# A change to a kernel

A Trainium2 kernel in raw Bass. Each change is traced through the code before it is run; then its result is given, and at the end why.

## The inputs

From the reference program:

~~~python
kernel_name = 'mk_flamingo_gated_d2_seqx_r8_78e6f4'
~~~

The reference program's inputs, by name, type and shape:

~~~text
x: float32 [8, 256, 128]
ctx_1024: float32 [8, 1601, 128]
fside_Bx16xSxS2_0: float32 [8, 16, 256, 1601]
fside_SxS2_0: float32 [256, 1601]
_lenS2: int32 [8]
mask_BxS2_bf0: bool [8, 1601]
g_xattn: float32 [2]
g_ffn: float32 [2]
L0_xattn_Wq: float32 [128, 128]
L0_xattn_bq: float32 [128]
L0_xattn_Wk: float32 [128, 128]
L0_xattn_bk: float32 [128]
L0_xattn_Wv: float32 [128, 128]
L0_xattn_bv: float32 [128]
L0_xattn_Wo: float32 [128, 128]
L0_xattn_bo: float32 [128]
L0_ffn_Wg: float32 [128, 8]
L0_ffn_W1: float32 [8, 128, 256]
L0_ffn_W2: float32 [8, 256, 128]
L1_xattn_ln_g: float32 [128]
L1_xattn_ln_b: float32 [128]
L1_xattn_Wq: float32 [128, 1024]
L1_xattn_bq: float32 [1024]
L1_xattn_Wk: float32 [128, 1024]
L1_xattn_bk: float32 [1024]
L1_xattn_Wv: float32 [128, 1024]
L1_xattn_bv: float32 [1024]
L1_xattn_Wo: float32 [1024, 128]
L1_xattn_bo: float32 [128]
L1_ffn_gate_weight: float32 [32, 128]
L1_ffn_e_score_correction_bias: float32 [32]
L1_ffn_experts_gate_up: float32 [32, 128, 128]
L1_ffn_experts_down: float32 [32, 128, 64]
L1_ffn_shared_gate_w: float32 [128, 128]
L1_ffn_shared_up_w: float32 [128, 128]
L1_ffn_shared_down_w: float32 [128, 128]
~~~

## The kernel

This version passes the check below. Parts that the changes do not touch are left out, as marked.

~~~python
from contextlib import ExitStack
import numpy as np
import concourse.bass as bass
import concourse.mybir as mybir
from concourse.alu_op_type import AluOpType as ALU
ACT = mybir.ActivationFunctionType
AX = mybir.AxisListType
F32 = mybir.dt.float32
F16 = mybir.dt.float16
I32 = mybir.dt.int32
U8 = mybir.dt.uint8
P = 128
B, T, E = 8, 256, 128
S = 1601
H = 16
TT = T // P
NT = B * TT
TOK = B * T
SC = -(-S // P)
FULL = S // P
# ... lines 21 to 35 left out
UB = H * TT
# ... lines 37 to 42 left out
def prime(nc, s):
    with nc.Block() as block:
        @block.sync
        def _(sp):
            for semaphore in s.to_prime:
                sp.sem_inc(semaphore[0], semaphore[1])
    s.to_prime.clear()
def ln_vector(nc, dve, m, s, src, dst, done_before):
    base = 6 * done_before
    for k in range(NT):
        ins = nc.vector.bn_stats(m.stats[:, k, :], src[:, k, :])
# ... lines 54 to 56 left out
        ins = nc.vector.bn_aggr(m.mv[:, k, :], m.stats[:, k, :])
# ... lines 58 to 63 left out
    for k in range(NT):
        ins = nc.vector.tensor_scalar(dst[:, k, :], src[:, k, :], m.mv[:, k, 0:1], m.rstd[:, k:k + 1],
# ... lines 66 to 71 left out
def block_load(nc, m, s, dram):
    with nc.Block() as block:
        @block.sync
        def _(sp):
            sp.dma_start(m.x[:, :, :], dram["x"].rearrange("b (t p) d -> p (b t) d", p=P)).then_inc(s.load, 16)
            for name in LOADED:
                getdst = m.loaded[name]
                sp.dma_start(getdst, m.source[name]).then_inc(s.load, 16)
            sp.wait_ge(s.load, 16 * (1 + len(LOADED)))
        @block.scalar
        def _(act):
            ln_scalar(nc, act, m, s, 0)
            act.wait_ge(s.load, 16 * (1 + len(LOADED)))
            nc.scalar.activation(m.gates[:, :], m.gates[:, :], ACT.Tanh).then_inc(s.tanh, 1)
            act.wait_ge(s.tanh, 1)
        @block.vector
        def _(dve):
            dve.wait_ge(s.load, 16 * (1 + len(LOADED)))
            ln_vector(nc, dve, m, s, m.x, m.xn, 0)
            nc.vector.memset(m.xn[:, NT:NT + TT, :], 0.0)
# ... lines 92 to 97 left out
VW = D0 + 1
HEADS = B * H
# ... lines 100 to 110 left out
SLOT_START = [sum(len(x) for x in SLOT_ORDER[:i]) for i in range(4)]
# ... lines 112 to 117 left out
def block_attention0(nc, m, s, dram):
    with ExitStack() as stack:
        def sb(name, shape, dt=F32):
            return stack.enter_context(nc.sbuf_tensor(name, shape, dt))
        w = Named()
        w.values = sb("a0_values", [P, B, SC, H, VW])
# ... lines 124 to 126 left out
        w.heads = sb("a0_heads", [P, NT, H, VW])
        w.kd = nc.dram_tensor("a0_kd", (B, AUG - 1, H, KW), F16, kind="Internal").ap()
        w.qd = nc.dram_tensor("a0_qd", (AUG, H, TOK), F16, kind="Internal").ap()
        w.md = nc.dram_tensor("a0_md", (4, T), F16, kind="Internal").ap()
# ... lines 131 to 135 left out
def tokens(v, tiles_first):
    return v.rearrange("e (b t p) -> e b p t", b=2, t=TT) if tiles_first else v.rearrange("e (b p t) -> e b p t", b=2, t=TT)
# ... lines 138 to 149 left out
def prepare0(nc, m, s, dram, w):
# ... lines 151 to 162 left out
    with ExitStack() as stack:
        def sb(name, shape, dt=F32):
            return stack.enter_context(nc.sbuf_tensor(name, shape, dt))
# ... lines 166 to 171 left out
        with nc.Block() as block:
            @block.sync
            def _(sp):
# ... lines 175 to 232 left out
            def _(pe):
# ... lines 234 to 271 left out
            def _(act):
                def take_context(nb, banks):
                    if nb >= 2:
                        act.wait_ge(kv_full, 4 + 8 * (nb - 1))
                    for q in banks:
                        act.wait_ge(t_full, 4 + 4 * nb + q + 1)
                        o, n = PIECE_AT[q], PIECE[q]
                        nc.scalar.copy(ctxT[:, nb % 2, o:o + n], m.psS[:, q * BANK:q * BANK + n]).then_inc(t_free[q], 1)
                def take_values(nb, banks):
                    for q in banks:
                        act.wait_ge(kv_full, 4 + 8 * nb + 4 + q + 1)
                        if q == 0:
                            nc.scalar.copy(w.values[0:REST, nb, FULL, :, 1:VW],
                                 w.banks[0][0:REST, 3 * P:4 * P].rearrange("p (h d) -> p h d", d=D0))
                        dst = w.values[:, nb, 0:FULL, :, :].rearrange("p (i j) h d -> p i j h d", j=4)[:, :, q, :, 1:VW]
                        nc.scalar.copy(dst, w.banks[q][:, 0:3 * P].rearrange("p (i h d) -> p i h d", h=H, d=D0)).then_inc(kv_free[q], 1)
# ... lines 288 to 295 left out
                for q in (0, 1):
                    act.wait_ge(t_full, q + 1)
                    nc.scalar.copy(tokens(xT[:, q * BANK:(q + 1) * BANK], False), tokens(m.psS[:, q * BANK:(q + 1) * BANK], True)).then_inc(t_free[q], 1)
                take_context(0, (0, 1))
                for q in range(4):
                    act.wait_ge(kv_free[q], 1)
                    nc.scalar.copy(qst[:, 0, q * BANK:(q + 1) * BANK], q32[:, q % 2, :]).then_inc(q_hi, 1)
# ... lines 303 to 309 left out
            def _(dve):
# ... lines 311 to 317 left out
                def take_values(nb, banks):
                    for q in banks:
                        dve.wait_ge(kv_full, 4 + 8 * nb + 4 + q + 1)
                        if q == 0:
                            nc.vector.tensor_copy(w.values[0:REST, nb, FULL, :, 1:VW],
                                 w.banks[0][0:REST, 3 * P:4 * P].rearrange("p (h d) -> p h d", d=D0))
                        dst = w.values[:, nb, 0:FULL, :, :].rearrange("p (i j) h d -> p i j h d", j=4)[:, :, q, :, 1:VW]
                        nc.vector.tensor_copy(dst, w.banks[q][:, 0:3 * P].rearrange("p (i h d) -> p i h d", h=H, d=D0)).then_inc(kv_free[q], 1)
# ... lines 326 to 334 left out
                def mask(r):
                    dst = w.mask_t[:, rounds[r][0]:rounds[r][-1] + 1, :]
                    dve.wait_ge(mask_loaded, 16 + 64 * (r + 1))
                    nc.vector.tensor_scalar(raw[:, :, :], raw[:, :, :], FAR, -FAR, ALU.min, ALU.max).then_inc(mask_step, 1)
                    dve.wait_ge(mask_step, 3 * r + 1)
                    nc.vector.tensor_copy(dst, raw[:, :, :]).then_inc(mask_step, 1)
                    dve.wait_ge(mask_step, 3 * r + 2)
                    nc.vector.scalar_tensor_tensor(dst, dst, lows[:, 0:1], raw[:, :, :], ALU.mult,
                                                   ALU.add).then_inc(mask_step, 1)
                for q in (2, 3):
                    dve.wait_ge(t_full, q + 1)
                    nc.vector.tensor_copy(tokens(xT[:, q * BANK:(q + 1) * BANK], False), tokens(m.psS[:, q * BANK:(q + 1) * BANK], True)).then_inc(t_free[q], 1)
                take_context(0, (2, 3))
                dve.wait_ge(bias_ready, 16)
                nc.vector.tensor_scalar(bq[:, :], bq[:, :], float(D0) ** -0.5, None, ALU.mult).then_inc(q_done, 1)
                dve.wait_ge(q_done, 1)
                for q in range(4):
                    dve.wait_ge(kv_full, q + 1)
                    if q >= 2:
                        dve.wait_ge(q_lo, q - 1)
                    nc.vector.tensor_scalar(q32[:, q % 2, :], w.banks[q][:, :], float(D0) ** -0.5, bq[:, 0:1],
                                            ALU.mult, ALU.add).then_inc(kv_free[q], 1)
                dve.wait_ge(cleared, 3)
                for nb in range(B):
                    if nb + 1 < B:
                        take_context(nb + 1, (2, 3))
                    keys(nb)
                    take_values(nb, (2, 3))
                    if nb == 0:
                        dve.wait_ge(pad_loaded, 16)
                        nc.vector.tensor_scalar(pad16[:, :], pad8[:, :], -1.0, None, ALU.mult).then_inc(padded, 1)
                    if 1 <= nb <= len(rounds):
                        mask(nb - 1)
            @block.gpsimd
            def _(pool):
                nc.gpsimd.memset(kst[:, :, :, PIECE[0]:BANK], 0.0).then_inc(cleared, 1)
                nc.gpsimd.memset(w.values[:, :, FULL, :, :], 0.0).then_inc(cleared, 1)
                pool.wait_ge(cleared, 2)
                nc.gpsimd.memset(w.values[0:REST, :, FULL, :, 0:1], 1.0)
                nc.gpsimd.memset(w.values[:, :, 0:FULL, :, 0:1], 1.0).then_inc(cleared, 1)
                nc.gpsimd.memset(w.keys[:, :, :], 0.0).then_inc(zeroed, 1)
                nc.gpsimd.memset(w.queries[:, :, :, :], 0.0).then_inc(zeroed, 1)
                for q in range(4):
                    pool.wait_ge(q_hi, q + 1)
                    nc.gpsimd.tensor_tensor(qst[:, 1, q * BANK:(q + 1) * BANK], q32[:, q % 2, :],
                                            qst[:, 0, q * BANK:(q + 1) * BANK], ALU.subtract).then_inc(q_lo, 1)
# ... lines 381 to 389 stand in the diff
        def sb(name, shape, dt=F32):
# ... lines 391 to 397 stand in the diff
        psA, psF, psO = [m.psT[0], m.psT[1]], m.psT[2][:, T:2 * T], [m.psT[2], m.psO]
# ... lines 399 to 416 stand in the diff
                sp.dma_start(mask[:, :, :, :], dram["attn_mask"]).then_inc(mask_loaded, 16)
                sp.dma_start(stackq[:, :], dram["stackq"]).then_inc(const_loaded, 16)
                sp.dma_start(fold[:, :], dram["fold0"]).then_inc(const_loaded, 16)
                for it in ITERATIONS:
                    g = it // 4 + 2
                    if it >= 0 and it % 4 < 2 and g < GROUPS0:
                        if g >= KEPT0:
                            last = 4 * (g - KEPT0) + 3
                            sp.wait_ge(b_full, 4 * last + 4)
                            sp.wait_ge(a_full, 8 * last + 8)
                            sp.wait_ge(max_stored[last % 2], 32 * (last // 2 + 1))
                            sp.wait_ge(max_stored[1 - last % 2], 32 * (last // 2 + 1))
                        if it % 4 == 0:
                            load_queries0(sp, w, g)
# ... lines 431 to 437 stand in the diff
                    buf, hh = place(n)
                    t, j = i // 4, i % 4
                    if i == 0 and n % 4 == 0:
                        pe.wait_ge(w.group_loaded[buf], GROUP_LOADS * (n // 4 // KEPT0 + 1))
                    p = 8 * n + i
                    if p >= 2:
                        pe.wait_ge(a_read, p - 1)
                    r, o = slice(64 * (j % 2), 64 * (j % 2) + 64), j // 2 * BANK
                    for q in range(4):
                        tokens = queries[r, buf, hh, :].rearrange("p (s t) -> p s t", t=TT)[:, 32 * q:32 * q + 32, t]
                        ins = nc.tensor.matmul(psA[i % 2][32 * q:32 * q + 32, 0:PIECE[j]], tokens,
                                               keys[r, 4 * buf + hh, o:o + PIECE[j]], start=True, stop=True,
                                               skip_group_check=True)
                    ins.then_inc(a_full, 1)
                def backward(n, sl):
                    buf, hh = place(n)
                    k = 4 * n + sl
                    if k >= 2:
                        pe.wait_ge(exp_done, k - 1)
                    region = 2 * BANK * (sl % 2)
                    chunks = [(x, bank, SLOT_BANKS[sl][bank][x]) for x in range(2) for bank in range(2)
                              if x < len(SLOT_BANKS[sl][bank])]
                    for x, bank, c in chunks:
                        r, o = slice(64 * bank, 64 * bank + 64), region + bank * BANK + x * T
                        for q in range(4):
                            nc.tensor.matmul(m.psS[32 * q:32 * q + 32, o:o + T], stackq[r, :],
                                             w.mask_t[r, c // 2 * 4 + q, :], start=(x == 0), stop=False,
                                             skip_group_check=True)
                    if sl == 0:
                        pe.wait_ge(max_stored[n % 2], 32 * (n // 2 + 1))
                    for x, bank, c in chunks:
                        r, o = slice(64 * bank, 64 * bank + 64), region + bank * BANK + x * T
                        for q in range(4):
                            ins = nc.tensor.matmul(m.psS[32 * q:32 * q + 32, o:o + T], keys[r, 4 * buf + hh, key_cols(c, q)],
                                                   queries[r, buf, hh, :], start=False, stop=True, skip_group_check=True)
                    ins.then_inc(b_full, 1)
                def weigh(n, sl):
# ... lines 475 to 481 stand in the diff
                        for half in range(2):
                            r, o = slice(64 * half, 64 * half + 64), 32 * (at % 4)
                            ins = nc.tensor.matmul(psO[half][o:o + VW, 0:T], w.values[r, b, PROB_ORDER[at], h, :],
                                                   probs[r, n % 2, at, :], start=(at < 4), stop=False,
# ... lines 486 to 501 stand in the diff
                for it in ITERATIONS:
                    for sl in range(4):
                        if 0 <= it < HEADS:
# ... lines 505 to 515 stand in the diff
                    act.wait_ge(b_full, 4 * n + sl + 1)
                    if sl == 0 and n >= 2:
                        act.wait_ge(pv_done, n - 1)
                    count = len(SLOT_ORDER[sl])
                    dst = probs[:, n % 2, SLOT_START[sl]:SLOT_START[sl] + count, :]
                    o = 2 * BANK * (sl % 2)
                    if sl == 3:
                        src = m.psS[:, o:o + 2 * BANK].rearrange("p (c t) -> p c t", c=2)[:, :, 0:T]
                    else:
                        src = m.psS[:, o:o + count * T].rearrange("p (c t) -> p c t", t=T)
# ... lines 526 to 548 stand in the diff
                    t, j = i // 4, i % 4
                    dve.wait_ge(a_full, 8 * n + i + 1)
                    nc.vector.tensor_tensor_reduce(junk[:, i % 2, 0:PIECE[j]], psA[i % 2][:, 0:PIECE[j]],
                                                   mask[:, t, j, 0:PIECE[j]], 1.0, LOWEST, ALU.add, ALU.max,
                                                   top[:, n % 2, t, j:j + 1]).then_inc(a_read, 1)
# ... lines 554 to 560 stand in the diff
                dve.wait_ge(mask_loaded, 16)
                nc.vector.tensor_scalar(mask[:, :, :, :], mask[:, :, :, :], FAR, -FAR, ALU.min, ALU.max).then_inc(clamped, 1)
                dve.wait_ge(clamped, 1)
                for n in range(HEADS):
                    for i in range(8):
                        row_max(n, i)
                    negative_max(n)
def finish0(nc, m, s, dram, w):
    normed, turned, taken, out_full = (s.sem(f"f0_{n}") for n in ("normed", "turned", "taken", "out_full"))
    steps = s.sem("f0_steps")
    with ExitStack() as stack:
        def sb(name, shape, dt=F32):
            return stack.enter_context(nc.sbuf_tensor(name, shape, dt))
        rec, out = sb("f0_rec", [P, NT, H]), sb("f0_out", [P, NT, E])
        oT, tmp = sb("f0_oT", [P, TOK]), sb("f0_tmp", [P, NT, E])
        with nc.Block() as block:
            @block.tensor
            def _(pe):
                def turn(q):
                    pe.wait_ge(normed, q + 1)
                    for k in range(4 * q, 4 * q + 4):
                        ins = nc.tensor.transpose(m.psS[:, k * P:(k + 1) * P], out[:, k, :], m.ident[:, :])
                    ins.then_inc(turned, 1)
                def project(q):
                    pe.wait_ge(taken, q + 1)
                    for k in range(4 * q, 4 * q + 4):
                        ins = nc.tensor.matmul(w.banks[q][:, k % 4 * P:(k % 4 + 1) * P], oT[:, k * P:(k + 1) * P],
                                               m.wo0[:, :], start=True, stop=True)
                    ins.then_inc(out_full, 1)
                turn(0)
                for q in range(4):
                    if q + 1 < 4:
                        turn(q + 1)
                    project(q)
            @block.scalar
            def _(act):
                for q in range(4):
                    act.wait_ge(turned, q + 1)
                    nc.scalar.copy(oT[:, q * BANK:(q + 1) * BANK], m.psS[:, q * BANK:(q + 1) * BANK]).then_inc(taken, 1)
            @block.vector
            def _(dve):
                step, done = chain(dve, steps)
                step(nc.vector.reciprocal(rec[:, :, :], w.heads[:, :, :, 0]))
                for q in range(4):
                    k = slice(4 * q, 4 * q + 4)
                    o4 = out[:, k, :].rearrange("p k (h d) -> p k h d", d=D0)
                    step(nc.vector.tensor_tensor(o4, w.heads[:, k, :, 1:VW],
                                                 rec[:, k, :].unsqueeze(3).to_broadcast([P, 4, H, D0]), ALU.mult))
                    nc.vector.tensor_tensor(out[:, k, :], out[:, k, :], m.bv0[:, :].unsqueeze(1).to_broadcast([P, 4, E]),
                                            ALU.add).then_inc(normed, 1)
                for q in range(4):
                    k = slice(4 * q, 4 * q + 4)
                    dve.wait_ge(out_full, q + 1)
                    step(nc.vector.tensor_tensor(tmp[:, k, :], w.banks[q][:, :].rearrange("p (k d) -> p k d", d=E),
                                                 m.bo0[:, :].unsqueeze(1).to_broadcast([P, 4, E]), ALU.add))
                    step(nc.vector.scalar_tensor_tensor(m.x[:, k, :], tmp[:, k, :], m.gates[:, 0:1], m.x[:, k, :],
                                                        ALU.mult, ALU.add))
# ... lines 618 to 626 left out
def pe_turn_x(nc, pe, m, normed, turned):
    pe.wait_ge(normed, 1)
    for k in range(NT):
        ins = nc.tensor.transpose(m.psS[:, k * P:(k + 1) * P], m.xn[:, k, :], m.ident[:, :])
        if k in (NT // 2 - 1, NT - 1):
            ins.then_inc(turned, 1)
def block_route0(nc, m, s, dram, load_experts):
    normed, turned, xt_act, xt_dve = (s.sem(f"r0_{n}") for n in ("normed", "turned", "xt_act", "xt_dve"))
    logits_done, exp_done, counts, counted, steps = (s.sem(f"r0_{n}") for n in ("logits", "exp", "counts", "counted", "steps"))
    BITS, STEPS = 30, 6
    with ExitStack() as stack:
        def sb(name, shape, dt=F32):
            return stack.enter_context(nc.sbuf_tensor(name, shape, dt))
        wg = sb("wg", [P, X0])
        probs, ge, flag, val = (sb(n, [P, NT, X0]) for n in ("r0_probs", "r0_ge", "r0_flag", "r0_val"))
        gt, eq, before = (sb(n, [P, NT, X0]) for n in ("r0_gt", "r0_eq", "r0_before"))
# ... lines 643 to 654 left out
        with nc.Block() as block:
            @block.sync
            def _(sp):
                sp.dma_start(wg[:, :], dram["wg"]).then_inc(s.weights, 16)
                load_experts(sp)
            @block.tensor
            def _(pe):
                pe_turn_x(nc, pe, m, normed, turned)
                pe.wait_ge(xt_act, 1)
                pe.wait_ge(xt_dve, 1)
                pe.wait_ge(s.weights, 16)
                for k in range(NT):
                    ins = nc.tensor.matmul(lg[:, k, :], m.xT[:, k * P:(k + 1) * P], wg[:, :], start=True, stop=True)
                ins.then_inc(logits_done, 1)
                with pe.Fori(0, BITS) as i:
                    pe.wait_ge(counts, i + 1)
                    nc.tensor.matmul(sums, m.ones[:, :], count[:, :], start=True, stop=True).then_inc(counted, 1)
                pe.wait_ge(counts, BITS + 1)
                nc.tensor.matmul(sums, m.ones[:, :], count[:, :], start=True, stop=True).then_inc(counted, 1)
                pe.wait_ge(counts, BITS + 2)
                eq2, before2 = (v[:, :, :].rearrange("p k e -> p (k e)") for v in (eq, before))
                nc.tensor.matmul(m.psT[2][:, 0:NT * X0], m.below[:, :], eq2, start=True, stop=False)
                nc.tensor.matmul(m.psT[2][:, 0:NT * X0], m.ones[:, :], before2, start=False, stop=True).then_inc(counted, 1)
            @block.scalar
            def _(act):
                ln_scalar(nc, act, m, s, 1)
                act.wait_ge(turned, 1)
                nc.scalar.copy(m.xT[:, 0:TOK // 2], m.psS[:, 0:TOK // 2]).then_inc(xt_act, 1)
                act.wait_ge(steps, 2)
                nc.scalar.activation(probs[:, :, :], probs[:, :, :], ACT.Exp).then_inc(exp_done, 1)
            @block.vector
            def _(dve):
# ... lines 687 to 689 left out
                dve.wait_ge(turned, 2)
# ... lines 691 to 743 left out
def block_experts0(nc, m, s, dram):
# ... lines 745 to 747 left out
    with ExitStack() as stack:
        def sb(name, shape, dt=F32):
            return stack.enter_context(nc.sbuf_tensor(name, shape, dt))
# ... lines 751 to 761 left out
        with nc.Block() as block:
            @block.tensor
            def _(pe):
# ... lines 765 to 796 left out
            def _(act):
                with act.Fori(0, TOK // BANK) as blk:
                    for e in range(X0):
                        n = turn(blk, e)
                        act.wait_ge(hidden, n + 1)
                        if e >= 2:
                            act.wait_ge(out_full, 1 + n - 1)
                        else:
                            act.wait_ge(out_full, 1 + blk * X0)
                        o = 2 * (e % 2) * BANK
                        nc.scalar.activation(act_out[:, e % 2, :], m.psS[:, o:o + 2 * BANK], ACT.Gelu).then_inc(gelu_done, 1)
            @block.vector
            def _(dve):
                nc.vector.memset(acc[:, :, :], 0.0).then_inc(zeroed, 1)
                dve.wait_ge(zeroed, 1)
                with dve.Fori(0, TOK // BANK) as blk:
                    for e in range(X0):
                        n = turn(blk, e)
                        dve.wait_ge(out_full, 1 + n + 1)
                        dve.wait_ge(added, 1 + n)
                        for k in range(KB):
                            tile = acc[:, bass.ds(blk * KB + k, 1), :].rearrange("p a d -> p (a d)")
                            ins = nc.vector.scalar_tensor_tensor(
                                tile, m.psT[e % 2][:, k * P:(k + 1) * P],
                                m.gate[:, bass.ds(blk * KB + k, 1), e:e + 1].rearrange("p a e -> p (a e)"), tile,
                                ALU.mult, ALU.add)
                        ins.then_inc(added, 1)
                dve.wait_ge(added, 1 + X0 * TOK // BANK)
                nc.vector.scalar_tensor_tensor(m.x[:, :, :], acc[:, :, :], m.gates[:, 1:2], m.x[:, :, :],
                                               ALU.mult, ALU.add).then_inc(zeroed, 1)
                dve.wait_ge(zeroed, 2)
# ... lines 828 to 853 left out
    for it in ITERATIONS1:
        for sl in range(SLOTS1):
# ... lines 856 to 872 left out
def block_attention1(nc, m, s, dram):
    with ExitStack() as stack:
        def sb(name, shape, dt=F32):
            return stack.enter_context(nc.sbuf_tensor(name, shape, dt))
# ... lines 877 to 898 left out
        w.top = sb("a1_top", [P, 2, 2, TT, 4])
        w.low, w.lowT = sb("a1_low", [P, 2, 2, TT, D1], F16), sb("a1_lowT", [P, 2, T], F16)
# ... lines 901 to 903 left out
        w.rec, w.inv = sb("a1_rec", [P, 2, 2, TT]), sb("a1_inv", [P, 2, T])
# ... lines 905 to 910 left out
def block_norm1(nc, m, s):
    with nc.Block() as block:
        @block.scalar
        def _(act):
            ln_scalar(nc, act, m, s, 2)
            ln_scalar(nc, act, m, s, 3)
        @block.vector
        def _(dve):
            ln_vector(nc, dve, m, s, m.x, m.xn, 2)
            ln_vector(nc, dve, m, s, m.xn, m.xn, 3)
def attention1(nc, m, s, dram, w):
# ... lines 922 to 930 left out
    q_sum, q_hi, q_lo, max_done = (s.sem(f"a1_{n}") for n in ("q_sum", "q_hi", "q_lo", "max_done"))
    b_full, exp_done, pv_done, sum_done = (s.sem(f"a1_{n}") for n in ("b_full", "exp_done", "pv_done", "sum_done"))
# ... lines 933 to 943 left out
    with nc.Block() as block:
        @block.sync
        def _(sp):
# ... lines 947 to 952 left out
            def load_masks(nb):
                if nb >= 2:
                    sp.wait_ge(max_done, PER_BATCH * (nb - 1))
# ... lines 956 to 968 left out
            for dst, src in ((w.lens[:, :], dram["lens"]), (w.gain[:, :], dram["ln_g"]), (w.shift[:, :], dram["ln_b"]),
# ... lines 970 to 972 left out
                sp.dma_start(dst, src).then_inc(loaded, 16)
# ... lines 974 to 995 left out
        def _(pe):
# ... lines 997 to 1022 left out
            def key(n, j, part):
# ... lines 1024 to 1029 left out
                for i, (split, moving) in enumerate(((0, hi), (1, hi), (0, lo))):
                    for hd in range(2):
                        c0 = p * P + 64 * hd
                        ins = nc.tensor.matmul(out[64 * hd:64 * hd + 64, 0:width], w.wk[:, part, split, c0:c0 + 64], moving,
                                               start=(i == 0), stop=(i == 2), skip_group_check=True)
# ... lines 1035 to 1048 left out
            def query(n):
# ... lines 1050 to 1052 left out
                for part in range(2):
                    for hd in range(2):
                        c0 = part * P + 64 * hd
                        ins = nc.tensor.matmul(out[64 * hd:64 * hd + 64, part * T:(part + 1) * T], w.wq[:, n % 2, c0:c0 + 64],
                                               m.xT[:, b * T:(b + 1) * T], start=True, stop=True, skip_group_check=True)
# ... lines 1058 to 1067 left out
            def turn_max(n):
                out = piece(("max", n))
                pe.wait_ge(max_done, n + 1)
                for t in range(TT):
                    for hd in range(2):
                        ins = nc.tensor.matmul(out[64 * hd:64 * hd + 64, t * P:(t + 1) * P], w.low[:, n % 2, hd, t, :],
                                               w.ident[:, :], start=True, stop=True, skip_group_check=True)
                ins.then_inc(near_full, 1)
            def scores(n, sl):
# ... lines 1077 to 1083 left out
                for x, c in enumerate(slot_chunks(sl)):
                    cols = slice(c * P, (c + 1) * P)
                    def add(hd, keys, queries, first):
                        r, o = slice(64 * hd, 64 * hd + 64), hd * BANK + x * T
                        return nc.tensor.matmul(m.psS[:, o:o + T], keys[r, cols], queries[r, :],
                                                start=(first and x == 0), stop=False, skip_group_check=True)
# ... lines 1090 to 1098 left out
            def weigh(n, sl):
                k = SLOTS1 * n + sl
                if sl == 0:
                    for v in range(4):
                        pe.wait_ge(near_free[bank_of(("value", n, v))], uses_of(("value", n, v)))
                    if n >= 2:
                        pe.wait_ge(out_done, n - 1)
                pe.wait_ge(exp_done, k + 1)
                for x, c in enumerate(slot_chunks(sl)):
                    for hd in range(2):
                        ins = nc.tensor.matmul(w.sums[n % 2][64 * hd:64 * hd + 64, 0:T],
                                               w.values[:, n % 2, c, 64 * hd:64 * hd + 64],
                                               w.probs[:, k % RING1, 2 * hd + x, :], start=(c == 0), stop=(c == SC - 1),
                                               skip_group_check=True)
                ins.then_inc(pv_done, 1)
            def total(n):
                pe.wait_ge(sum_done, SLOTS1 * (n + 1))
                out = piece(("sums", n))
                for hd in range(2):
                    for t in range(TT):
                        for part in range(2):
                            o = t * P + 64 * part
                            ins = nc.tensor.matmul(out[64 * part:64 * part + 64, hd * TT + t:hd * TT + t + 1],
                                                   w.acc[:, n % 2, hd, o:o + 64], m.ones[:, 0:1],
                                                   start=(hd == 0 and t == 0), stop=True, skip_group_check=True)
                ins.then_inc(near_full, 1)
            def spread(n):
                pe.wait_ge(rec_done, n + 1)
                for t in range(TT):
                    for hd in range(2):
                        ins = nc.tensor.matmul(w.sums[n % 2][64 * hd:64 * hd + 64, T + t * P:T + (t + 1) * P],
                                               w.rec[:, n % 2, hd, t:t + 1].to_broadcast([P, 64]), m.ident[:, :],
                                               start=False, stop=True, skip_group_check=True)
# ... lines 1132 to 1138 left out
            def leave(b):
                out = piece(("leave", b))
                pe.wait_ge(near_free[bank_of(("project", b))], uses_of(("project", b)))
                for t in range(TT):
# ... lines 1143 to 1151 left out
            for it in ITERATIONS1:
                for sl in range(SLOTS1):
# ... lines 1154 to 1171 left out
                    if sl == 0 and is_pair(it - 1):
                        weigh(it - 1, SLOTS1 - 1)
                    if sl > 0 and is_pair(it):
                        weigh(it, sl - 1)
# ... lines 1176 to 1184 left out
        def _(act):
# ... lines 1186 to 1188 left out
            def exponent(n, sl):
                k = SLOTS1 * n + sl
                act.wait_ge(b_full, k + 1)
                if k >= RING1:
                    act.wait_ge(pv_done, k - RING1 + 1)
# ... lines 1194 to 1196 left out
                dst = w.probs[:, k % RING1, :, :].rearrange("p (h x) t -> p h x t", h=2)[:, :, 0:count, :]
                nc.scalar.activation(dst, src, ACT.Exp).then_inc(exp_done, 1)
# ... lines 1199 to 1229 left out
            def take_value(n, v):
                src = take(("value", n, v))
                if n >= 2:
                    act.wait_ge(pv_done, SLOTS1 * (n - 1))
                c0, c1 = GROUPS[v][0], GROUPS[v][-1] + 1
                r = rows(c1 - 1)
                nc.scalar.copy(w.values[0:r, n % 2, c0:c1, :], src[0:r, 0:(c1 - c0) * P]
                               .rearrange("p (c d) -> p c d", d=P)).then_inc(near_free[bank_of(("value", n, v))], 1)
            def key_hi(n, j):
# ... lines 1239 to 1242 left out
                nc.scalar.copy(w.khi[:, n % KEPT1, o:o + width], w.kt[:, o:o + width]).then_inc(k_hi, 1)
            def query_hi(n):
# ... lines 1245 to 1247 left out
                nc.scalar.copy(w.qhi[:, n % KEPT1, :], w.q32[:, :]).then_inc(q_hi, 1)
            def take_max(n):
                src = take(("max", n))
                nc.scalar.copy(w.lowT[:, n % 2, :], src[:, 0:T]).then_inc(near_free[bank_of(("max", n))], 1)
            def take_inverse(n):
# ... lines 1253 to 1255 left out
                nc.scalar.copy(w.inv[:, n % 2, :], w.sums[n % 2][:, T:2 * T]).then_inc(r_taken, 1)
# ... lines 1257 to 1264 left out
            for i in range(3):
                nc.scalar.copy(weights(i)[0], raw(i)).then_inc(w_hi, 1)
# ... lines 1267 to 1299 left out
        def _(dve):
# ... lines 1301 to 1344 left out
            def negative_max(n):
# ... lines 1346 to 1352 left out
                nc.vector.tensor_reduce(w.low[:, n % 2, :, :, 0:1].rearrange("p h t o -> p h (t o)"),
                                        w.top[:, n % 2, :, :, :], AX.X, ALU.max, negate=True).then_inc(max_done, 1)
# ... lines 1355 to 1385 left out
            def invert_sums(n):
# ... lines 1387 to 1389 left out
                nc.vector.reciprocal(w.rec[:, n % 2, :, :].rearrange("p h t -> p (h t)"), src[:, 0:2 * TT]
# ... lines 1391 to 1400 left out
            def take_left(b):
                name = ("leave", b)
                src = take(name)
                xs = m.x[:, b * TT:(b + 1) * TT, :]
# ... lines 1405 to 1445 left out
        def _(pool):
# ... lines 1447 to 1509 left out
def block_route1(nc, m, s, dram, load_experts):
    normed, turned, xt_act, xt_dve = (s.sem(f"r1_{n}") for n in ("normed", "turned", "xt_act", "xt_dve"))
    logits_done, sig_done, steps, loaded = (s.sem(f"r1_{n}") for n in ("logits", "sig", "steps", "loaded"))
    with ExitStack() as stack:
        def sb(name, shape, dt=F32):
            return stack.enter_context(nc.sbuf_tensor(name, shape, dt))
# ... lines 1516 to 1525 left out
        with nc.Block() as block:
            @block.sync
            def _(sp):
                sp.dma_start(wg[:, :], dram["wg1"]).then_inc(loaded, 16)
                sp.dma_start(bias[:, :], dram["expert_bias"].to_broadcast([P, X1])).then_inc(loaded, 16)
                load_experts(sp)
            @block.tensor
            def _(pe):
                pe_turn_x(nc, pe, m, normed, turned)
                pe.wait_ge(xt_act, 1)
                pe.wait_ge(xt_dve, 1)
                pe.wait_ge(loaded, 32)
                for k in range(NT):
                    ins = nc.tensor.matmul(lg[:, k, :], m.xT[:, k * P:(k + 1) * P], wg[:, :], start=True, stop=True)
                ins.then_inc(logits_done, 1)
            @block.scalar
            def _(act):
                ln_scalar(nc, act, m, s, 4)
                act.wait_ge(turned, 1)
                nc.scalar.copy(m.xT[:, 0:TOK // 2], m.psS[:, 0:TOK // 2]).then_inc(xt_act, 1)
                act.wait_ge(logits_done, 1)
                nc.scalar.activation(score[:, :, :], lg, ACT.Sigmoid).then_inc(sig_done, 1)
            @block.vector
            def _(dve):
                ln_vector(nc, dve, m, s, m.x, m.xn, 4)
                nc.vector.memset(total[:, :], 0.0).then_inc(normed, 1)
                dve.wait_ge(turned, 2)
# ... lines 1553 to 1555 left out
                step, _ = chain(dve, steps)
# ... lines 1557 to 1592 left out
def block_experts1(nc, m, s, dram):
    N = PAIRS + 1
    KB = BANK // P
    loaded, weights_turned, weights_ready, mixed = (s.sem(f"e1_{n}") for n in ("loaded", "turned", "ready", "mixed"))
    projected, silu_done = s.sem("e1_projected"), s.sem("e1_silu")
    inner_done, out_full, added = (s.from_one(f"e1_{n}") for n in ("inner_done", "out_full", "added"))
    with ExitStack() as stack:
        def sb(name, shape, dt=F32):
            return stack.enter_context(nc.sbuf_tensor(name, shape, dt))
# ... lines 1602 to 1606 left out
        def load_experts(sp):
            for dst, src in ((wgate, dram["e1_gate"]), (wup, dram["e1_up"]), (wdown, dram["e1_down"]),
                             (spread, dram["spread"])):
                sp.dma_start(dst[:, :, :], src).then_inc(loaded, 16)
# ... lines 1611 to 1615 left out
        with nc.Block() as block:
            @block.tensor
            def _(pe):
# ... lines 1619 to 1623 left out
                def up(blk, p):
# ... lines 1625 to 1633 left out
                    tokens = bass.ds(blk * BANK, BANK)
                    nc.tensor.matmul(weight, spread[:, p, :], c_hi[:, tokens], start=True, stop=False)
                    nc.tensor.matmul(weight, spread[0:X1, p, :], c_lo[:, tokens],
                                     start=False, stop=True).then_inc(projected, 1)
                def down(blk, p):
# ... lines 1639 to 1641 left out
                    for k in range(KB):
                        ins = nc.tensor.matmul(m.psO[:, k * P:(k + 1) * P], inner[:, p % 2, k * P:(k + 1) * P],
                                               wdown[:, p, :], start=(p == 0 and k == 0), stop=(p == N - 1),
                                               skip_group_check=True)
# ... lines 1646 to 1653 left out
            def _(act):
                act.wait_ge(weights_turned, 1)
                nc.scalar.copy(c_hi[0:X1, :], m.psS[0:X1, :]).then_inc(weights_ready, 1)
                with act.Fori(0, TOK // BANK) as blk:
                    for p in range(N):
                        n = turn(blk, p)
                        act.wait_ge(projected, n + 1)
                        nc.scalar.activation(silu[:, p % 2, :], banks[p % 2][0], ACT.Silu).then_inc(silu_done, 1)
            @block.vector
            def _(dve):
# ... lines 1664 to 1684 left out
def build(nc, dram):
    with ExitStack() as stack:
        def sb(name, shape, dt=F32):
            return stack.enter_context(nc.sbuf_tensor(name, shape, dt))
        def sem(name):
            return stack.enter_context(nc.semaphore(name))
# ... lines 1691 to 1696 left out
        s.sem, s.from_one, s.to_prime = sem, from_one, to_prime
        s.load, s.ln, s.ln_sqrt, s.tanh = (sem(n) for n in ("load", "ln", "ln_sqrt", "tanh"))
        s.stored, s.passed, s.weights = (sem(n) for n in ("stored", "passed", "weights"))
        m.x, m.xn = sb("x", [P, NT, E]), sb("xn", [P, NT + TT, E])
# ... lines 1701 to 1703 left out
        m.earlier, m.weight8 = sb("earlier", [P, GR, GR]), sb("weight8", [P, X0])
# ... lines 1705 to 1707 left out
        m.psT = [stack.enter_context(nc.psum_tensor(f"psT{i}", [P, BANK], F32)) for i in range(2)]
        m.psX = stack.enter_context(nc.psum_tensor("psX", [P, 2, BANK], F32))
        m.psT.append(m.psX[:, 0, :])
        m.psO = m.psX[:, 1, :]
# ... lines 1712 to 1733 left out
        with nc.Block() as block:
            @block.sync
            def _(sp):
                sp.dma_start(dram["out"].rearrange("b (t p) d -> p (b t) d", p=P), m.x[:, :, :]).then_inc(s.stored, 16)
                sp.wait_ge(s.stored, 16)
def constants():
# ... lines 1740 to 1746 left out
    return dict(
# ... lines 1748 to 1753 left out
        earlier=np.broadcast_to((np.arange(GR)[None, :] < np.arange(GR)[:, None]).astype(f), (P, GR, GR)).copy(),
        weight8=np.broadcast_to(np.arange(X0, 0, -1).astype(f), (P, X0)).copy(),
# ... lines 1756 to 1761 left out
        fold0=(p[:, None] % 32 == np.arange(VW)[None, :]).astype(f),
        key_rows=key_rows(),
        scanreset=np.broadcast_to((np.arange(NT * X1) % X1 != 0).astype(f), (P, NT * X1)).copy(),
# ... lines 1765 to 1775 left out
def by_quarter(a):
    out = np.zeros((2 * QUARTERS * 32, T), a.dtype)
    out[0:S] = a.T.reshape(S, TT, P).transpose(0, 2, 1).reshape(S, T)
# ... lines 1779 to 1797 left out
def kernel(**inputs):
# ... lines 1799 to 1802 left out
    arrays.update(
        x=a["x"], ctx=a["ctx_1024"], mask_t=by_quarter(a["fside_SxS2_0"]),
        attn_mask=by_piece(a["fside_SxS2_0"]).reshape(TT, P, 4, BANK).transpose(1, 0, 2, 3),
# ... lines 1806 to 1831 left out
~~~

## The check

Each version is built for the chip and then run in the instruction-level simulator with its race detector on. The run must end, and the outputs must be finite and agree with the reference within bounds. A version can fail by a data race, a semaphore race, a deadlock, NaN or inf, wrong values, a read of memory that it has not written, or a refusal by the build. The simulator fills memory that was never written with NaN and refuses most reads of bytes that still belong to an earlier tile. The race detector takes semaphore waits and drains, with what follows from them, as order. Queue order serves between TensorE's matmuls and transposes, except in the row-tile case below; on another engine it does not order a compute instruction's write after an earlier compute instruction's read, whatever the distance. It also counts as data races, when nothing orders them, two engines on one PSUM bank and 32-partition quadrant, reads included; two matmuls from different row tiles of one tiling mode into one bank and quadrant; and two Pool instructions in which different Q7 cores both read or both write the same 16 partitions, the cores being counted from each operand's start partition. A wait on an engine's compute instruction covers its earlier compute instructions. Most reads of SBUF or PSUM bytes last written under another tensor's name are refused, padding included.

## Change 1, to the kernel above

~~~diff
--- before.py
+++ after.py
@@ -381,9 +381,10 @@
 def attend0(nc, m, s, dram, w):
     a_full, a_read, max_done, b_full = (s.sem(f"a0_{n}") for n in ("a_full", "a_read", "max_done", "b_full"))
     exp_done, pv_done, out_taken = (s.sem(f"a0_{n}") for n in ("exp_done", "pv_done", "out_taken"))
-    fold_full, fold_taken, max_out = (s.sem(f"a0_{n}") for n in ("fold_full", "fold_taken", "max_out"))
+    fold_full, fold_taken, summed = (s.sem(f"a0_{n}") for n in ("fold_full", "fold_taken", "summed"))
     const_loaded, mask_loaded, cleared, clamped = (
         s.sem(f"a0_{n}") for n in ("const_loaded", "mask_loaded", "cleared", "clamped"))
+    max_out = [s.sem(f"a0_max_out{i}") for i in range(2)]
     max_stored = [s.sem(f"a0_max_stored{i}") for i in range(2)]
     GROUP_LOADS = 16 * 6
     with ExitStack() as stack:
@@ -391,7 +392,7 @@
             return stack.enter_context(nc.sbuf_tensor(name, shape, dt))
         mask = sb("a0_mask", [P, TT, 4, BANK])
         probs = sb("a0_probs", [P, 2, SC, T])
-        turned = sb("a0_turned", [P, 8, 2, T])
+        halves, turned = sb("a0_halves", [P, 3, 2, T]), sb("a0_turned", [P, 3, T])
         junk, top = sb("a0_junk", [P, 2, BANK], F16), sb("a0_top", [P, 2, TT, 4])
         lowest = sb("a0_lowest", [P, 4, TT], F16)
         stackq, fold = sb("a0_stackq", [P, 32], F16), sb("a0_fold", [P, VW])
@@ -399,18 +400,23 @@
         keys, queries = w.keys, w.queries
         def place(n):
             return n // 4 % KEPT0, n % 4
-        AHEAD0 = 3
+        AHEAD0 = 4
         ITERATIONS = range(-AHEAD0, HEADS + 2)
         with nc.Block() as block:
             @block.sync
             def _(sp):
+                def store_max(n):
+                    sp.wait_ge(max_done, n + 1)
+                    if n >= 2:
+                        sp.wait_ge(max_out[n % 2], 16 * (n // 2))
+                    if n >= 4:
+                        sp.wait_ge(max_stored[n % 2], 32 * (n // 2 - 1))
+                    sp.dma_start(w.md[n % 4].rearrange("(p t) -> p t", t=TT), lowest[:, n % 4, :]).then_inc(max_out[n % 2], 16)
                 def give_max(n):
                     buf, hh = place(n)
-                    sp.wait_ge(max_done, n + 1)
+                    sp.wait_ge(max_out[n % 2], 16 * (n // 2 + 1))
                     if n >= 2:
                         sp.wait_ge(max_stored[n % 2], 32 * (n // 2))
-                    sp.dma_start(w.md[n % 4].rearrange("(p t) -> p t", t=TT), lowest[:, n % 4, :]).then_inc(max_out, 16)
-                    sp.wait_ge(max_out, 16 * (n + 1))
                     for p0 in (0, 64):
                         r = p0 + MAX_ROW
                         sp.dma_start(queries[r:r + 1, buf, hh, :], w.md[n % 4:n % 4 + 1, :]).then_inc(max_stored[n % 2], 16)
@@ -431,7 +437,9 @@
                         else:
                             load_keys0(sp, w, g)
                     if 0 <= it + AHEAD0 < HEADS:
-                        give_max(it + AHEAD0)
+                        store_max(it + AHEAD0)
+                    if 0 <= it + AHEAD0 - 1 < HEADS:
+                        give_max(it + AHEAD0 - 1)
             @block.tensor
             def _(pe):
                 def forward(n, i):
@@ -475,7 +483,7 @@
                     b, h = n // H, n % H
                     if sl == 0 and n > 0:
                         pe.wait_ge(out_taken, n)
-                    if sl == 3 and n >= 4 and n % 4 == 0:
+                    if sl == 0 and n >= 6 and n % 4 == 2:
                         pe.wait_ge(fold_taken, n // 4)
                     pe.wait_ge(exp_done, 4 * n + sl + 1)
                     for at in range(SLOT_START[sl], SLOT_START[sl] + len(SLOT_ORDER[sl])):
@@ -486,16 +494,13 @@
                                                    skip_group_check=True)
                     if sl == 3:
                         ins.then_inc(pv_done, 1)
-                def gather(gr):
-                    pe.wait_ge(out_taken, 4 * gr + 4)
-                    pe.wait_ge(fold_taken, gr)
-                    for hh in range(4):
-                        tokens = turned[:, (4 * gr + hh) % 8, :, :].rearrange("p z (s t) -> p z s t", t=TT)
-                        for t in range(TT):
-                            o = (TT * hh + t) * VW
-                            for z in range(2):
-                                ins = nc.tensor.matmul(psF[:, o:o + VW], tokens[:, z, :, t], fold[:, :], start=False,
-                                                       stop=False, skip_group_check=True)
+                def gather(n):
+                    pe.wait_ge(summed, n + 1)
+                    tokens = turned[:, n % 3, :].rearrange("p (s t) -> p s t", t=TT)
+                    for t in range(TT):
+                        o = (TT * (n % 4) + t) * VW
+                        ins = nc.tensor.matmul(psF[:, o:o + VW], tokens[:, :, t], fold[:, :], start=False, stop=False,
+                                               skip_group_check=True)
                     ins.then_inc(fold_full, 1)
                 pe.wait_ge(const_loaded, 32)
                 pe.wait_ge(cleared, 1)
@@ -505,11 +510,14 @@
                             backward(it, sl)
                         if 0 <= it + AHEAD0 < HEADS:
                             forward(it + AHEAD0, 2 * sl)
+                        if sl > 0 and 0 <= it - 1 < HEADS:
+                            weigh(it - 1, sl - 1)
+                        if sl == 3 and 0 <= it - 2 < HEADS:
+                            gather(it - 2)
+                        if 0 <= it + AHEAD0 < HEADS:
                             forward(it + AHEAD0, 2 * sl + 1)
-                        if 0 <= it - 1 < HEADS:
-                            weigh(it - 1, sl)
-                        if sl == 2 and it >= 5 and it % 4 == 1:
-                            gather(it // 4 - 1)
+                        if sl == 3 and 0 <= it - 1 < HEADS:
+                            weigh(it - 1, 3)
             @block.scalar
             def _(act):
                 def exponent(n, sl):
@@ -526,23 +534,31 @@
                     nc.scalar.activation(dst, src, ACT.Exp).then_inc(exp_done, 1)
                 def take_out(n):
                     act.wait_ge(pv_done, n + 1)
-                    if n >= 8:
-                        act.wait_ge(fold_full, n // 4 - 1)
-                    nc.scalar.copy(turned[:, n % 8, :, :], m.psX[:, :, 0:T]).then_inc(out_taken, 1)
+                    if n >= 3:
+                        act.wait_ge(summed, n - 2)
+                    nc.scalar.copy(halves[:, n % 3, :, :], m.psX[:, :, 0:T]).then_inc(out_taken, 1)
                 def take_heads(gr):
                     b, g = gr // NG0, gr % NG0
-                    act.wait_ge(fold_full, gr + 1)
+                    act.wait_ge(fold_full, 4 * gr + 4)
                     dst = w.heads[:, TT * b:TT * b + TT, 4 * g:4 * g + 4, :].rearrange("p t h d -> p h t d")
                     nc.scalar.copy(dst, psF[:, 0:4 * TT * VW].rearrange("p (h t d) -> p h t d", t=TT, d=VW)
                                    ).then_inc(fold_taken, 1)
                 for it in ITERATIONS:
                     for sl in range(4):
-                        if sl == 3 and it >= 5 and it % 4 == 1:
-                            take_heads(it // 4 - 1)
                         if 0 <= it < HEADS:
                             exponent(it, sl)
-                        if sl == 3 and 0 <= it - 1 < HEADS:
-                            take_out(it - 1)
+                    if 0 <= it - 1 < HEADS:
+                        take_out(it - 1)
+                    if it >= 5 and it % 4 == 1:
+                        take_heads(it // 4 - 1)
+            @block.gpsimd
+            def _(pool):
+                for n in range(HEADS):
+                    pool.wait_ge(out_taken, n + 1)
+                    if n >= 3:
+                        pool.wait_ge(fold_full, n - 2)
+                    nc.gpsimd.tensor_tensor(turned[:, n % 3, :], halves[:, n % 3, 0, :], halves[:, n % 3, 1, :],
+                                            ALU.add).then_inc(summed, 1)
             @block.vector
             def _(dve):
                 def row_max(n, i):
@@ -554,7 +570,7 @@
                 def negative_max(n):
                     dve.wait_ge(a_read, 8 * n + 8)
                     if n >= 4:
-                        dve.wait_ge(max_out, 16 * (n - 3))
+                        dve.wait_ge(max_out[n % 2], 16 * (n // 2 - 1))
                     nc.vector.tensor_reduce(lowest[:, n % 4, :], top[:, n % 2, :, :], AX.X, ALU.max,
                                             negate=True).then_inc(max_done, 1)
                 nc.vector.memset(m.psX[:, :, :], 0.0).then_inc(cleared, 1)
~~~

### Trace

1. The hunks in order.
 - Semaphores: `max_out` becomes two, by parity of n. `summed` is new.
 - SBUF: `turned` [P, 8, 2, T] gives way to `halves` [P, 3, 2, T] and `turned` [P, 3, T].
 - `AHEAD0` goes from 3 to 4.
 - SP: `give_max` is split into `store_max(it + 4)` and `give_max(it + 3)`.
 - PE `weigh`: the `fold_taken` wait moves from sl 3, n % 4 == 0 to sl 0, n % 4 == 2.
 - PE `gather` becomes one head per call, gated by `summed`, and the slot order changes.
 - ACT: `take_out` fills `halves`, `take_heads` waits for `4 * gr + 4`, and the order is now exponents, `take_out`, `take_heads`.
 - Pool: a new block adds the two halves.
 - DVE: `negative_max` waits on the split `max_out`.

2. Do the split `max_out` counts name the right stores? `store_max(2)` waits for `max_out[0]` ≥ 16, so store 0 has landed before store 2 is issued. `give_max(0)` waits for 16 and `give_max(2)` for 32. SP issues store n+1 before give n, and store n+2 only later, so no other DMA of that parity is in flight. `negative_max(4)` waits for 16 (store 0), n=5 for 16 (store 1) and n=6 for 32 (stores 0 and 2), so `lowest[:, n % 4]` is free. The Trainium skill warns that two DMAs in flight on one semaphore can satisfy a count early; the parity split with the wait before each issue excludes that.

3. Is `w.md[n % 4]` free at `store_max(4)`? It waits for `max_stored[0]` ≥ 32, which is both reads of n=0. For n=6 it is 64, covering n=0 and n=2. `give_max(2)` waits for 32 before adding more, so these counts are exact as well. Closed.

4. Can the longer lead hang SP? At it=-4 `store_max(0)` needs forward(0), which PE issues at it=-4. `give_max(0)` follows `store_max(1)` at it=-3, and backward(0) needs it at it=0. For a reload, g = it//4 + 2 with last = 4*(g - KEPT0) + 3. The value of `KEPT0` is in a line left out. The last give issued before SP iteration it is it+2, the same before and after the change, so that part of the reload condition is unchanged. With a value of 3, the reload at it=4 needs backward(3) and give 3, given at it=0. At the end, `give_max(127)` comes at it=124, inside the range. No cycle is seen.

5. The Pool chain. `take_out(n)` writes `halves[:, n % 3]` after `summed` ≥ n-2, so the add of n-3 has finished reading. Pool n waits for `out_taken` n+1, and for `fold_full` n-2, so gather(n-3) has finished with `turned[:, n % 3]`. `gather(n)` waits for `summed` n+1. First trip: take_out(0) in ACT it=1, Pool 0, gather(0) in PE it=2. Last: gather(127) at it=129. Operands are SBUF fp32 starting at partition 0, legal for Pool, and each core keeps its own 16 partitions. `halves` and `turned` are written under their own names before being read.

6. Do the written-bits serve a per-head gather? `psF` is columns 256..511 of bank `psX[:, 0]`, and `psO[0]` uses columns 0..255 of that bank. `weigh` starts with `start=(at < 4)`, one matmul per quadrant, clearing the bits of the whole bank per quadrant. The Trainium skill states that such a start clears bits and leaves the data. Gather(0) follows weigh(1, 0) and overwrites columns 0..17. Gather(1) follows weigh(2, 0) and overwrites 18..35, while columns 0..17 keep their data. Gather(127) has no weigh of its own iteration, but weigh(127, 0) at it=128 cleared the bits and gather(126) touched other columns. Values come out right. The column sets are disjoint and the gather's matmuls have `start=False`, so the open sums in `psO` survive too.

7. Which ACT reads of bank `psX[:, 0]` meet PE writes? `take_out(n)` waits for `pv_done` n+1, set on weigh(n, 3), and gather(n-1) is earlier on PE, so it is covered. The next PE write is weigh(n+1, 0), behind `pe.wait_ge(out_taken, n)` with its own n. Closed for `take_out`.

8. The same question for `take_heads(gr)`. For gr=0 ACT runs it at it=5: exponent(5, 0..3), `take_out(4)`, then `take_heads(0)`, which reads `psF[:, 0:72]`, all four quadrants of bank `psX[:, 0]`. Its wait `fold_full` ≥ 4 is gather(3), already before weigh(4, 3), so it starts right after `take_out(4)`.

9. What holds PE meanwhile? After weigh(4, 3) at it=5, PE at it=6 does backward(6, 0), waiting for `exp_done` ≥ 23, and forward work. Then come backward(6, 1), waiting for 24, forward(10, 2) and weigh(5, 0). The waits of weigh(5, 0) are `out_taken` ≥ 5, which is `take_out(4)`, and `exp_done` ≥ 21. The fold condition `n >= 6 and n % 4 == 2` is false for n=5. Count 24 of `exp_done` is exponent(5, 3), earlier on ACT than `take_heads(0)`. The forward waits on `a_read` and `group_loaded` do not follow from it.

10. Does a later count order it? backward(6, 2) waits for `exp_done` 25, which is exponent(6, 0), after `take_heads(0)` on ACT; but weigh(5, 0) has gone out by then. weigh(6, 0) waits for `fold_taken` 1, one head late. So weigh(5, 0) writes `psO[0]` in every quadrant of the bank that `take_heads(0)` is reading, with nothing between. The removed wait, at weigh(4, 3) for the old order, gave that protection. The Trainium skill counts a PE write beside a ScalarE read in one bank and quadrant as a collision even at disjoint columns. The pair recurs for n=9, 13, and so on.

11. Remaining places: `probs` slots are freed by `pv_done` n-1 for n ≥ 2, unchanged. SBUF shrinks: 9216 bytes a partition against 16384.

12. Weighing: the semaphore counts, the Pool ring and the written-bits all hold. The `take_heads(0)` read against the weigh(5, 0) write is unordered on every schedule, and likely overlaps in time since both are released by `take_out(4)`. The forecast is a data race by PSUM bank conflict.

Verdict before the run: it fails with a data race (chance of passing: 4 in 100).

### Result

The version failed with a data race.

~~~text
PsumBankConflict: PSUM bank conflict (core 0): PE WRITE(psX) and the earlier Activation READ(psX) both use PSUM bank 6, partitions 0-31, and nothing orders them: the earlier instruction is Activation instruction #110 and engine PE is only synchronized with Activation instructions through #109.
Prior Instruction I-26052 : ACT TensorCopy wait:S[a0_fold_full]>=4 out=[dt.float32@a0_heads_set:[[2304, 128], [9, 4], [144, 2], [1, 9]]] in=[dt.float32@psX_set+256:[[1024, 128], [1, 72]]]  update:S[a0_fold_taken]++1
Current Instruction I-3806 :  PE Matmult wait:S[a0_exp_done]>=21 out=[dt.float32@psX_set:[[1024, 9], [1, 256]]] in=[dt.float32@a0_probs_set+3328:[[6656, 64], [1, 256]], dt.float32@a0_values_set+45:[[14976, 64], [1, 9]]] start_tensor_calc=True stop_tensor_calc=False tile_size=(64, 32) tile_position=(0, 0) 
~~~

## Trying a fix

Steps 9 and 10 found this: in bank 6, PE's start matmul of weigh(5, 0), waiting `exp_done` >= 21, meets the ACT copy of `take_heads(0)`, #110, while PE is synchronized only through #109. The `fold_taken` wait must stand at n % 4 == 1, also before `gather(4)`.

~~~diff
--- before.py
+++ after.py
@@ -484,5 +484,5 @@
                     if sl == 0 and n > 0:
                         pe.wait_ge(out_taken, n)
-                    if sl == 0 and n >= 6 and n % 4 == 2:
+                    if sl == 0 and n >= 5 and n % 4 == 1:
                         pe.wait_ge(fold_taken, n // 4)
                     pe.wait_ge(exp_done, 4 * n + sl + 1)
~~~

weigh(5, 0) now waits for `fold_taken` 1, weigh(9, 0) for 2, so every later PE write to bank 6, `gather(4)` included, follows the copy. ACT can reach `take_heads(0)` first: gather(3), weigh(4, 3) and backward(5, 3) all precede weigh(5, 0) on PE, so no cycle arises. `take_heads(31)` has no weigh after it. The remaining risk is a hidden fault in left-out lines, for instance a reload order under the longer lead. Chance of passing: 87 in 100.

The patched version passed the check.

The pass confirms, for the check, that the moved wait orders the copy before the next writes of that bank; a chip did not run it. It cures the fault and adds no more order than needed. All of the change stays; the overlap of `take_heads` with the next head's weighing goes. "Must stand at n % 4 == 1" is too strong: `take_heads` before `take_out`, with the old wait at `weigh(4, 3)`, would order it too.

## Why change 1 failed

Two engines on one PSUM bank and quadrant need an order between them, even at different columns; the rule is the check's, and step 10 rightly gives it for the chip. Before the change, a `fold_taken` wait ahead of the last weighing of every fourth head gave it. On a chip, an overlap raises `PSUM_COLLISION`, with wrong data mostly read; this was not run there.

The trace in hindsight. Steps 8 to 10 hold and decided it: the read starts after the increment that releases the next writer, and the first `exp_done` count that would cover it is awaited too late on PE.

Step 4 rested partly on the left-out value of `KEPT0`. The patched version keeps the split `max_out`, the lead of 4, the Pool ring and the per-head gather, and the check found no fault in them.

To carry over. When two engines use one PSUM bank and quadrant and the instructions of either are reordered, check that a wait ahead of one engine's next access covers, directly or through a third engine, the other engine's last access or a later compute instruction of that engine. An access placed after every increment so covered is unordered, even at other columns.
